# A change to a kernel

A Trainium2 kernel in raw Bass. Each change is traced through the code before it is run; then its result is given, and at the end why.

## The inputs

From the reference program:

~~~python
kernel_name = 'mk_decoder_postln_d1_seqx_r4_9bbc1a'
~~~

The reference program's inputs, by name, type and shape:

~~~text
x: float32 [8, 256, 512]
ctx_512: float32 [8, 256, 128]
L0_attn_Wq: float32 [512, 512]
L0_attn_Wk: float32 [512, 128]
L0_attn_Wv: float32 [512, 128]
L0_attn_Wo: float32 [512, 512]
L0_xattn_Wq: float32 [512, 512]
L0_xattn_Wkv_expand: float32 [1024, 128]
L0_xattn_Wout: float32 [512, 512]
L0_ffn_amp_w: float32 [512, 512]
L0_ffn_amp_b: float32 [512]
L0_ffn_ph_w: float32 [512, 512]
L0_ffn_ph_b: float32 [512]
L0_ffn_ent_w: float32 [2, 512, 2048]
L0_ffn_ent_b: float32 [2, 2048]
L0_ffn_ent_pw: float32 [2, 2048, 512]
L0_ffn_ent_pb: float32 [2, 512]
L0_ffn_path_w: float32 [2, 2, 512, 512]
L0_ffn_path_b: float32 [2, 2, 512]
L0_ffn_phase: float32 [2, 2, 512]
L0_ffn_ln3_g: float32 [2, 512]
L0_ffn_ln3_b: float32 [2, 512]
L0_ffn_ln4_g: float32 [2, 512]
L0_ffn_ln4_b: float32 [2, 512]
~~~

## The kernel

This version passes the check below. Parts that the changes do not touch are left out, as marked.

~~~python
from contextlib import ExitStack
import concourse.bass as bass
from concourse import mybir
F32 = mybir.dt.float32
F32R = mybir.dt.float32r
BF16 = mybir.dt.bfloat16
ALU = mybir.AluOpType
ACT = mybir.ActivationFunctionType
AX = mybir.AxisListType
P = 128
B, S, D = 8, 256, 512
L = 128
NH, HD = 16, 32
NKV = 4
KT = D // P
TT = S // P
HG = P // HD
NG = NH // HG
EW = 4 * D
ET = EW // P
NL, NP = 2, 2
BT = 4
NB = B * S // (BT * P)
EPS = 1e-5
SCALE = HD ** -0.5
MASKED = -1e30
SQRT_HALF = 0.5 ** 0.5
PI = 3.141592653589793
MOD_LINKS = 8
KV = NKV * HD
OFF_K = 0
OFF_V = OFF_K + KT * KV
OFF_Q = OFF_V + KT * KV
OFF_CKV = OFF_Q + KT * D
OFF_WO = OFF_CKV + 2 * D
OFF_CQ = OFF_WO + KT * D
OFF_COUT = OFF_CQ + KT * D
W_ATT = OFF_COUT + KT * D
OFF_AMP, OFF_PH = 0, KT * D
OFF_ENT = [2 * KT * D, 4 * KT * D]
OFF_PATH = [3 * KT * D, 5 * KT * D]
W_FFN = 6 * KT * D
class Plan:
    def __init__(self, full, drained, s_hi=None):
        self.full, self.drained = full + [s_hi], drained + [None]
        self.base = [1] * len(self.full)
        self.count = [0] * len(self.full)
        self.per = [0] * len(self.full)
        self.at = {}
        self.ring = 0
    def after(self, it=0):
        p = Plan(self.full[:-1], self.drained[:-1], self.full[-1])
        p.base = [b + it * n + c for b, n, c in zip(self.base, self.per, self.count)]
        p.ring = self.ring
        return p
    def loop(self):
        self.per = list(self.count)
        return self
    def take(self, name, bank):
        self.count[bank] += 1
        self.at[name] = (bank, self.count[bank])
    def take_hi(self, name):
        self.take(("hi", name), len(self.full) - 1)
    def bank(self, name):
        return self.at[name][0]
    def value(self, it, name):
        bank, k = self.at[name]
        return it * self.per[bank] + (self.base[bank] + k)
    def begin(self, eng):
        for sem in self.full + self.drained:
            if sem is not None:
                eng.sem_inc(sem, 1)
class Banks:
    def __init__(self, eng, plan, it):
        self.eng, self.plan, self.it = eng, plan, it
    def wait_free(self, name):
        self.eng.wait_ge(self.plan.drained[self.plan.bank(name)], self.plan.value(self.it, name) - 1)
    def wait_full(self, name):
        self.eng.wait_ge(self.plan.full[self.plan.bank(name)], self.plan.value(self.it, name))
    def wait_hi(self, name):
        self.wait_full(("hi", name))
    def wait_drained(self, name):
        self.eng.wait_ge(self.plan.drained[self.plan.bank(name)], self.plan.value(self.it, name))
    def filled(self, name, ins):
        ins.then_inc(self.plan.full[self.plan.bank(name)], 1)
    def drain(self, name, ins):
        ins.then_inc(self.plan.drained[self.plan.bank(name)], 1)
def groups_of(cross, nxt):
    return (list(range(NG)) if cross else []) + (list(range(NG, 2 * NG)) if nxt else [])
def schedule(cross, nxt, proj):
    n = len(groups_of(cross, nxt))
    ev = []
    if cross:
        ev += [("ck", 0), ("ck", 1), ("wo", 0), ("wo", 1)]
    if nxt:
        ev += [("sv", 0), ("sv", 1)]
    if cross:
        ev += [("x1t", 0)]
    if nxt:
        ev += [("sq", 1)]
    if cross:
        ev += [("x1t", 1)]
    if nxt:
        ev += [("sq", 2)]
    if cross:
        ev += [("cq", 0), ("cq", 1)]
    for i in range(n + 2):
        ev.append(("step", i))
        if i == 0 and cross:
            ev += [("cq", 2), ("cq", 3), ("ck", 2), ("ck", 3)] + [("cv", t) for t in range(TT)]
        if i == 0 and nxt:
            ev.append(("sq", 3))
        if i == 0 and not cross:
            ev.append(("weights", 0))
        if i == 1 and not cross:
            ev.append(("weights", 1))
        if i == n - 2 and cross and nxt:
            ev.append(("wout", 0))
        if i == n - 1 and cross and nxt:
            ev.append(("wout", 1))
        if i == n and proj:
            ev.append(("sk", 0))
    if cross and not nxt:
        ev += [("wout", 0), ("wout", 1)]
    if proj:
        ev.append(("sq", 0))
    return ev
N_RING = 5
T_BANKS, O_BANK = (5, 6), 7
SPLIT = ("sk", "sq", "ck", "x1t", "cq")
def attention_plan(plan, cross, nxt, proj):
    def ring(name):
        plan.take(name, plan.ring % N_RING)
        plan.ring += 1
    n = len(groups_of(cross, nxt))
    for kind, i in schedule(cross, nxt, proj):
        if kind == "step":
            if i < n:
                for j in range(HG):
                    ring(("S", i, j))
            for js in ((0, 1), (2, 3)):
                if 1 <= i <= n:
                    for j in js:
                        plan.take(("T", i - 1, j), T_BANKS[j % 2])
                if i >= 2 and js[0] == 0:
                    plan.take(("O", i - 2), O_BANK)
        elif kind != "weights":
            ring((kind, i))
            if kind in SPLIT:
                plan.take_hi((kind, i))
    return plan
def wait_alone(eng, sem, value, s_passed):
    eng.wait_ge(sem, value)
    eng.sem_inc(s_passed, 1)
def split_products(t, out, lhs, rhs, kts, first=True, last=True):
    for n, k in enumerate(kts):
        for m, (a, b) in enumerate(((0, 0), (0, 1), (1, 0))):
            ins = t.matmul(out, lhs(a, k), rhs(b, k), start=first and n == 0 and m == 0,
                           stop=last and n == len(kts) - 1 and m == 2, skip_group_check=True)
    return ins
def build(nc, A):
    with ExitStack() as whole:
        def sem(name):
            return whole.enter_context(nc.semaphore(name))
        def sb(ctx, name, shape, dt=F32):
            return ctx.enter_context(nc.sbuf_tensor(name, shape, dt))
        banks = [whole.enter_context(nc.psum_tensor(f"bank{i}", [P, 512], F32)) for i in range(8)]
# ... lines 168 to 172 left out
        with ExitStack() as ctx:
            W = sb(ctx, "w_ffn", [P, 2, W_FFN], F32R)
# ... lines 175 to 180 left out
def attention_phase(nc, ctx, sb, sem, A, banks, x2, ident, s_const, s_passed):
    W = sb(ctx, "w_att", [P, 2, W_ATT], F32R)
# ... lines 183 to 188 left out
    sv = sb(ctx, "sv", [P, TT, KV])
    cqT = sb(ctx, "cqT", [P, 2, NG, S], F32R)
    ckT = sb(ctx, "ckT", [P, 2, NG, S], F32R)
    cv = sb(ctx, "cv", [P, TT, D])
    PW = S // 2 + S
    RING = 2 * HG
# ... lines 195 to 210 left out
    ident16 = sb(ctx, "ident16", [P, P], BF16)
    mask16 = sb(ctx, "mask16", [P, 2, P], BF16)
# ... lines 213 to 226 left out
    PRO = [("sk", 0), ("sq", 0)]
# ... lines 228 to 231 left out
    FIRST, LOOP, SECOND_LAST, LAST = (0, 1, 1), (1, 1, 1), (1, 1, 0), (1, 0, 0)
# ... lines 233 to 241 left out
    def every_iteration(eng, body):
        body(-1, plan_first, *FIRST)
        with eng.Fori(0, B - 2) as b:
            body(b, plan_loop, *LOOP)
        body(B - 2, plan_6, *SECOND_LAST)
        body(B - 1, plan_7, *LAST)
    def group_number(b, groups, i):
        return b * (2 * NG) + (NG + groups[i] + 1)
    x2f = x2[:, :, :].rearrange("p t d -> p (t d)")
# ... lines 251 to 261 left out
    KEYS, QUERIES, VALUES = 1, 1 + KT, 2 + KT
    LOTS = [(0, KEYS), (KEYS, VALUES), (VALUES, VALUES + 6), (VALUES + 6, len(pieces))]
    with nc.Block() as block:
        @block.sync
        def _(q):
# ... lines 267 to 269 left out
            def load(what, b):
                dst, src, s_ = {"xT": (xT_raw[:, :, :], xT_of, s_xT), "ctx": (ctx_raw[:, :], ctx_of, s_ctx),
                                "x": (xres[:, :, :], x_of, s_x)}[what]
                q.dma_start(dst, src[b]).then_inc(s_, 16)
            def load_weights(n):
                _, dst, src = matrices[n]
                k = dst.shape[1] // src.shape[1]
                q.dma_start(dst.rearrange("p (k n) -> p k n", k=k), src.rearrange("(k p) n -> p k n", p=P)).then_inc(s_wraw[n], 16)
# ... lines 278 to 286 left out
            load("x", 0)
            def next_loads(b, last):
                wait_alone(q, s_cs, b + 1, s_passed)
                load("ctx", b + 1)
                if not last:
                    wait_alone(q, s_xs, b + 2, s_passed)
                    load("xT", b + 2)
                wait_alone(q, s_norm, b * (2 * TT) + 2 * TT, s_passed)
                load("x", b + 1)
            with q.Fori(0, B - 2) as b:
# ... lines 297 to 299 left out
        def _(g):
            plan_pro.begin(g)
            g.memset(ident[:, :], 0.0).then_inc(s_const, 1)
            g.memset(ident16[:, :], 0.0).then_inc(s_const, 1)
            g.memset(mask16[:, :, :], 0.0).then_inc(s_const, 1)
            g.memset(half[:, :], -0.5).then_inc(s_const, 1)
            g.wait_ge(s_const, 4)
            for m in (ident, ident16):
                g.affine_select(out=m[:, :], in_=m[:, :], compare_op=ALU.not_equal, fill=1.0, base=0,
                                pattern=[[-1, P]], channel_multiplier=1).then_inc(s_const, 1)
            g.affine_select(out=mask16[:, :, :], in_=mask16[:, :, :], compare_op=ALU.is_ge, fill=MASKED, base=0,
                            pattern=[[0, 2], [-1, P]], channel_multiplier=1).then_inc(s_const, 1)
            def split(hi, lo, raw, s_h, s_l, n):
                g.tensor_scalar(hi, raw, 1.0, 1.0, ALU.mult, ALU.mult).then_inc(s_h, 1)
                g.wait_ge(s_h, n)
                g.tensor_tensor(lo, raw, hi.bitcast(F32), ALU.subtract).then_inc(s_l, 1)
            def split_x(b):
                wait_alone(g, s_xT, b * 16 + 16, s_passed)
                split(xT[:, 0, :, :], xT[:, 1, :, :], xT_raw[:, :, :], s_xh, s_xs, b)
            def split_ctx(b):
                wait_alone(g, s_ctx, b * 16 + 16, s_passed)
                split(ctxT[:, 0, :], ctxT[:, 1, :], ctx_raw[:, :], s_ch, s_cs, b + 1)
            def body(b, plan, cross, nxt, proj):
                k = Banks(g, plan, b)
                groups = groups_of(cross, nxt)
                def copies(i):
                    n = group_number(b, groups, i)
                    wait_alone(g, s_rden, n, s_passed)
                    src = rden[:, i % 2, :, :].rearrange("p (j o) t -> p t j o", o=1).broadcast_to([P, TT, HG, HD])
                    g.tensor_scalar(rwide[:, i % 2, :, :].rearrange("p t (j d) -> p t j d", j=HG), src, 1.0, 1.0, ALU.mult, ALU.mult).then_inc(s_wide, 1)
                def split_output(i):
                    k.wait_drained(("O", i))
                    g.sem_inc(s_passed, 1)
                    oT = oT_cross if groups[i] < NG else oT_self
                    t = groups[i] % NG
                    split(oT[:, 0, t, :], oT[:, 1, t, :], o32[:, i % 2, :], s_oh, s_os, group_number(b, groups, i))
                def rstd_of(ai, i):
                    n = b * (2 * TT) + (ai * TT + i + 1)
                    wait_alone(g, s_agg, n, s_passed)
                    g.tensor_scalar(rstd[:, i, 0:1], mv[:, i, 1:2], EPS, None, ALU.add).then_inc(s_var, 1)
                    g.wait_ge(s_var, n)
                    g.tensor_tensor(rstd[:, i, 1:2], rstd[:, i, 0:1], half[:, :], ALU.pow).then_inc(s_rstd, 1)
                for kind, i in schedule(cross, nxt, proj):
                    if kind == "wo":
                        rstd_of(0, i)
                    elif kind == "wout":
                        rstd_of(1, i)
                    elif kind == "step":
                        if 1 <= i <= len(groups):
                            copies(i - 1)
                        if i >= 2:
                            split_output(i - 2)
                    elif (kind, i) == ("sq", KT - 1) and proj:
                        k.wait_full((kind, i))
                        split_x(b + 2)
                        if not cross:
                            split_ctx(0)
                    elif (kind, i) == ("cv", TT - 1) and nxt:
                        k.wait_full((kind, i))
                        split_ctx(b + 1)
            every_iteration(g, body)
        @block.scalar
        def _(s):
            def weights(lot):
                for n, off, raw in pieces[slice(*lot)]:
                    s.wait_ge(s_wraw[n], 16)
                    s.activation(W[:, 0, off:off + D], raw, ACT.Copy).then_inc(s_whi, 1)
            def hi(k, name, out, scale=1.0):
                k.wait_full(name)
                src = banks[k.plan.bank(name)][:, 0:512 if len(out.shape) == 3 else S]
                if len(out.shape) == 3:
                    src = src.rearrange("p (k s) -> p k s", k=KT)
                s.activation(out, src, ACT.Copy, scale=scale).then_inc(s_hi, 1)
            def values(k, name, out):
                k.wait_full(name)
                k.drain(name, s.activation(out, banks[k.plan.bank(name)][:, 0:out.shape[1]], ACT.Copy))
            def projection(k, kind, i):
                if kind == "sk":
                    hi(k, (kind, i), skT[:, 0, :])
                elif kind == "sq":
                    hi(k, (kind, i), sqT[:, 0, i, :], SCALE)
                elif kind == "ck":
                    hi(k, (kind, i), ckT[:, 0, i, :])
                elif kind == "cq":
                    hi(k, (kind, i), cqT[:, 0, i, :], SCALE)
                elif kind == "x1t":
                    hi(k, (kind, i), x1T[:, 0, :, i * P:(i + 1) * P])
                elif kind == "sv":
# ... lines 388 to 396 left out
            projection(k, "sq", 0)
            def body(b, plan, cross, nxt, proj):
                k = Banks(s, plan, b)
                groups = groups_of(cross, nxt)
                def step(i):
                    if 1 <= i <= len(groups):
                        k.wait_full(("T", i - 1, 0))
                        k.drain(("T", i - 1, 0), s.activation(probT[:, ((i - 1) % 2) * HG, :], banks[plan.bank(("T", i - 1, 0))][:, 0:PW], ACT.Copy))
                    if i >= len(groups):
                        return
                    for j in range(HG):
                        slot = (i % 2) * HG + j
                        s.wait_ge(s_max, b * (2 * NG * HG) + (NG + groups[i]) * HG + j + 1)
                        bank = banks[plan.bank(("S", i, j))]
                        s.activation(prob[:, slot, 0:P], bank[:, 0:P], ACT.Exp, bias=nmax[:, slot, 0:1], accum_out=den[:, i % 2, j, 0:1])
                        k.drain(("S", i, j), s.activation(prob[:, slot, P:PW], bank[:, P:PW], ACT.Exp, bias=nmax[:, slot, 1:2],
                                                          accum_out=den[:, i % 2, j, 1:2]))
                for kind, i in schedule(cross, nxt, proj):
                    if kind == "step":
                        step(i)
                    elif kind == "weights":
                        weights(LOTS[2 + i])
                    else:
                        projection(k, kind, i)
            every_iteration(s, body)
        @block.vector
        def _(v):
            def weights(lot):
                for i in range(*lot):
                    _, off, raw = pieces[i]
                    v.wait_ge(s_whi, i + 1)
                    v.tensor_tensor(W[:, 1, off:off + D], raw, W[:, 0, off:off + D].bitcast(F32), ALU.subtract).then_inc(s_wlo, 1)
            def lo(k, name, hi, out, scale=1.0):
                k.wait_hi(name)
                src = banks[k.plan.bank(name)][:, 0:512 if len(out.shape) == 3 else S]
                if len(out.shape) == 3:
                    src = src.rearrange("p (k s) -> p k s", k=KT)
                k.drain(name, v.scalar_tensor_tensor(out, src, scale, hi.bitcast(F32), ALU.mult, ALU.subtract))
            def projection(k, kind, i):
                if kind == "sk":
                    lo(k, (kind, i), skT[:, 0, :], skT[:, 1, :])
                elif kind == "sq":
                    lo(k, (kind, i), sqT[:, 0, i, :], sqT[:, 1, i, :], SCALE)
                elif kind == "ck":
                    lo(k, (kind, i), ckT[:, 0, i, :], ckT[:, 1, i, :])
                elif kind == "cq":
                    lo(k, (kind, i), cqT[:, 0, i, :], cqT[:, 1, i, :], SCALE)
                elif kind == "x1t":
                    lo(k, (kind, i), x1T[:, 0, :, i * P:(i + 1) * P], x1T[:, 1, :, i * P:(i + 1) * P])
            v.wait_ge(s_x0, 1)
            v.tensor_tensor(xT[:, 1, :, :], xT_raw[:, :, :], xT[:, 0, :, :].bitcast(F32), ALU.subtract).then_inc(s_xs, 1)
            weights(LOTS[0])
            k = Banks(v, plan_pro, 0)
            weights(LOTS[1])
            projection(k, "sk", 0)
            projection(k, "sq", 0)
            def body(b, plan, cross, nxt, proj):
                k = Banks(v, plan, b)
                groups = groups_of(cross, nxt)
                def maxima(i, j):
                    slot = (i % 2) * HG + j
                    k.wait_full(("S", i, j))
                    bank = banks[plan.bank(("S", i, j))]
                    v.tensor_reduce(nmax[:, slot, 0:1], bank[:, 0:P], AX.X, ALU.max, negate=True)
                    v.tensor_reduce(nmax[:, slot, 1:2], bank[:, P:PW], AX.X, ALU.max, negate=True).then_inc(s_max, 1)
                def probT_tile(i, j):
                    k.wait_full(("T", i, j))
                    k.drain(("T", i, j), v.tensor_copy(probT[:, (i % 2) * HG + j, :], banks[plan.bank(("T", i, j))][:, 0:PW]))
                def reciprocals(i):
                    k.wait_drained(("S", i, HG - 1))
                    v.reciprocal(rden[:, i % 2, :, :], den[:, i % 2, :, :]).then_inc(s_rden, 1)
                def output(i):
                    n = group_number(b, groups, i)
                    k.wait_full(("O", i))
                    bank = banks[plan.bank(("O", i))]
                    v.tensor_copy(rT[:, i % 2, :], bank[:, S:2 * S]).then_inc(s_rT, 1)
                    v.wait_ge(s_rT, n)
                    if i >= 2:
                        v.wait_ge(s_os, n - 2)
                    k.drain(("O", i), v.tensor_tensor(o32[:, i % 2, :], bank[:, 0:S], rT[:, i % 2, :], ALU.mult))
                def step(i):
                    n = len(groups)
                    if i < n:
                        maxima(i, 0)
                    if 1 <= i <= n:
                        probT_tile(i - 1, 1)
                    if i < n:
                        for j in range(1, HG):
                            maxima(i, j)
                    if 1 <= i <= n:
                        reciprocals(i - 1)
                    if i >= 2:
                        output(i - 2)
                    if 1 <= i <= n:
                        probT_tile(i - 1, 2)
                        probT_tile(i - 1, 3)
                def add_and_measure(ai, i):
                    name, n = (("wo", "wout")[ai], i), b * (2 * TT) + (ai * TT + i + 1)
                    k.wait_full(name)
                    if ai == 0:
                        v.wait_ge(s_x, b * 16 + 16)
                    else:
                        v.wait_ge(s_norm, b * (2 * TT) + (i + 1))
                    k.drain(name, v.tensor_tensor(xres[:, i, :], banks[plan.bank(name)][:, :], xres[:, i, :], ALU.add))
                    k.wait_drained(name)
                    v.bn_stats(stats[:, i, :], xres[:, i, :]).then_inc(s_bn, 1)
                    wait_alone(v, s_bn, n, s_passed)
                    v.bn_aggr(mv[:, i, :], stats[:, i, :]).then_inc(s_agg, 1)
                def normalise(ai, i, out):
                    v.wait_ge(s_rstd, b * (2 * TT) + (ai * TT + i + 1))
                    v.tensor_scalar(out, xres[:, i, :], mv[:, i, 0:1], rstd[:, i, 1:2], ALU.subtract, ALU.mult).then_inc(s_norm, 1)
                ready = None
                for kind, i in schedule(cross, nxt, proj):
                    if kind == "step":
                        step(i)
                    elif kind == "weights":
                        weights(LOTS[2 + i])
                    elif kind == "wo":
                        add_and_measure(0, i)
                        normalise(0, i, xres[:, i, :])
# ... lines 517 to 525 left out
            every_iteration(v, body)
            v.wait_ge(s_norm, B * 2 * TT)
        @block.tensor
        def _(t):
            def feature_major(k, name, w, src, kts):
                k.wait_free(name)
                k.filled(name, split_products(t, banks[k.plan.bank(name)][:, 0:S], w, src, kts))
            def token_major(k, name, src, w, kts, width):
                k.wait_free(name)
                k.filled(name, split_products(t, banks[k.plan.bank(name)][:, 0:width], src, w, kts))
            def weight(off, h, row, first, n):
                return W[:, h, off + row * D + first:off + row * D + first + n]
            def projection(k, kind, i):
                name, tok = (kind, i), slice(i * P, (i + 1) * P)
                if kind == "sk":
                    feature_major(k, name, lambda h, c: W[:, h, OFF_K + c * KV:OFF_K + (c + 1) * KV], lambda h, c: xT[:, h, c, :], range(KT))
                elif kind == "sv":
                    token_major(k, name, lambda h, c: xT[:, h, c, tok], lambda h, c: W[:, h, OFF_V + c * KV:OFF_V + (c + 1) * KV], range(KT), KV)
                elif kind == "sq":
                    feature_major(k, name, lambda h, c: weight(OFF_Q, h, c, i * P, P), lambda h, c: xT[:, h, c, :], range(KT))
                elif kind == "ck":
                    feature_major(k, name, lambda h, c: weight(OFF_CKV, h, 0, i * P, P), lambda h, c: ctxT[:, h, :], [0])
                elif kind == "cv":
                    token_major(k, name, lambda h, c: ctxT[:, h, tok], lambda h, c: weight(OFF_CKV, h, 1, 0, D), [0], D)
                elif kind == "cq":
                    feature_major(k, name, lambda h, c: weight(OFF_CQ, h, c, i * P, P), lambda h, c: x1T[:, h, c, :], range(KT))
            k = Banks(t, plan_pro, 0)
            t.wait_ge(s_xs, 1)
            t.wait_ge(s_wlo, KEYS)
            projection(k, "sk", 0)
            t.wait_ge(s_wlo, QUERIES)
            projection(k, "sq", 0)
            t.wait_ge(s_wlo, VALUES)
            t.wait_ge(s_const, 7)
            def body(b, plan, cross, nxt, proj):
                k = Banks(t, plan, b)
                groups = groups_of(cross, nxt)
                def scores(i):
                    g = groups[i] % NG
                    qT, kT = (cqT, lambda h: ckT[:, h, g, :]) if groups[i] < NG else (sqT, lambda h: skT[:, h, :])
                    if groups[i] < NG:
                        k.wait_drained(("cq", g))
                        k.wait_drained(("ck", g))
                    elif g > 0:
                        k.wait_drained(("sq", g))
                    bank = [banks[plan.bank(("S", i, j))] for j in range(HG)]
                    for j in range(HG):
                        k.wait_free(("S", i, j))
                        diag = bank[j][:, :].rearrange("p (a b c) -> p a b c", a=2, b=2)[:, :, 0, :]
                        t.matmul(diag, ident16[:, :], mask16[:, :, :], start=True, stop=False, skip_group_check=True)
                    for qt in range(TT):
                        for m, (x, y) in enumerate(((0, 0), (0, 1), (1, 0))):
                            for j in range(HG):
                                rows = slice(HD * j, HD * (j + 1))
                                ins = t.matmul(bank[j][:, P * qt:P * qt + P * (qt + 1)], qT[rows, x, g, qt * P:(qt + 1) * P],
                                               kT(y)[rows, 0:P * (qt + 1)], start=False, stop=qt == TT - 1 and m == 2, skip_group_check=True)
                                if qt == TT - 1 and m == 2:
                                    k.filled(("S", i, j), ins)
                def transposes(i, j):
                    k.wait_drained(("S", i, j))
                    k.wait_free(("T", i, j))
                    bank = banks[plan.bank(("T", i, j))]
                    for c in range(3):
                        ins = t.transpose(bank[:, c * P:(c + 1) * P], prob[:, (i % 2) * HG + j, c * P:(c + 1) * P], ident[:, :])
                    k.filled(("T", i, j), ins)
                def outputs(i):
                    g = groups[i] % NG
                    k.wait_free(("O", i))
                    bank = banks[O_BANK]
                    for j in range(HG):
                        k.wait_drained(("T", i, j))
                    for kt in range(2):
                        for j in range(HG):
                            v_ = cv[:, kt, HD * (HG * g + j):HD * (HG * g + j + 1)] if groups[i] < NG else sv[:, kt, HD * j:HD * (j + 1)]
                            t.matmul(bank[HD * j:HD * (j + 1), kt * P:S], v_, probT[:, (i % 2) * HG + j, kt * S:S + kt * P],
                                     start=kt == 0, stop=kt == 1, skip_group_check=True)
                    t.wait_ge(s_wide, group_number(b, groups, i))
                    for qt in range(TT):
                        ins = t.transpose(bank[:, S + qt * P:S + (qt + 1) * P], rwide[:, i % 2, qt, :], ident[:, :])
                    k.filled(("O", i), ins)
                def project_out(ai, i):
                    name, off, oT = ((("wo", i), OFF_WO, oT_self), (("wout", i), OFF_COUT, oT_cross))[ai]
                    k.wait_free(name)
                    for c in range(KT):
                        if i == 0:
                            t.wait_ge(s_os, b * (2 * NG) + (ai * NG + c + 1))
                        ins = split_products(t, banks[plan.bank(name)][:, :], lambda h, c: oT[:, h, c, i * P:(i + 1) * P],
                                             lambda h, c: weight(off, h, c, 0, D), [c], first=c == 0, last=c == KT - 1)
                    k.filled(name, ins)
                for kind, i in schedule(cross, nxt, proj):
                    if kind == "step":
                        if i < len(groups):
                            scores(i)
                        if 1 <= i <= len(groups):
                            transposes(i - 1, 0)
                            transposes(i - 1, 1)
                        if i >= 2:
                            outputs(i - 2)
                        if 1 <= i <= len(groups):
                            transposes(i - 1, 2)
                            transposes(i - 1, 3)
                    elif kind == "wo":
                        project_out(0, i)
                    elif kind == "wout":
                        project_out(1, i)
                    elif kind == "x1t":
                        t.wait_ge(s_norm, b * (2 * TT) + (i + 1))
                        k.wait_free((kind, i))
                        for c in range(KT):
                            ins = t.transpose(banks[plan.bank((kind, i))][:, c * P:(c + 1) * P], xres[:, i, c * P:(c + 1) * P], ident[:, :])
                        k.filled((kind, i), ins)
                    elif kind != "weights":
# ... lines 638 to 642 left out
                        if (kind, i) == ("cq", 0):
                            for u in range(TT):
                                k.wait_drained(("x1t", u))
                        projection(k, kind, i)
            every_iteration(t, body)
def fusion_phase(nc, ctx, sb, sem, A, banks, W, bias, x2, xT, ident, s_passed):
    R, HR = 4, 2
# ... lines 650 to 656 left out
    NM = NP * KT
    mod = sb(ctx, "mod", [P, NL * NM])
    turns = sb(ctx, "turns", [P, NL * NM])
    diag = t32[:, :, :].rearrange("p z (c j) -> p (z c) j", j=P)
# ... lines 661 to 680 left out
    MOD_BANKS = (KT + 1, KT + 2)
    layers = W[:, :, 2 * KT * D:].rearrange("p h (l z c) -> p h l z c", l=NL, z=2)
    gates = W[:, :, 0:2 * KT * D].rearrange("p h (l c) -> p h l c", l=2)
    SUM_LINKS = 3 + 3 * KT
    AUX = 2 * KT
    FIN = 3 * KT
    AHEAD = {s_lo.name: R, s_prod.name: R, s_tile.name: 1, s_acc.name: 1, s_t32.name: 1}
    ahead = lambda s_: AHEAD[s_.name]
    def own(k):
        return slice(k * P, (k + 1) * P)
    with nc.Block() as block:
# ... lines 692 to 695 left out
                def load(kt):
                    wait_alone(q, s_lo, l * ET + (kt + 1 - R + ahead(s_lo)), s_passed)
                    wait_alone(q, s_prod, l * ET + (kt + 1 - R + ahead(s_prod)), s_passed)
                    q.dma_start(raw[:, kt % R, 0, :], A["ent_wT"][l, kt * P:(kt + 1) * P, :]).then_inc(s_raw[kt % R], 16)
                    q.dma_start(raw[:, kt % R, 1, :], A["ent_pw"][l, kt * P:(kt + 1) * P, :]).then_inc(s_raw[kt % R], 16)
                def load_aux(n):
                    if n < 2:
                        wait_alone(q, s_t32, l * KT + ahead(s_t32), s_passed)
                    elif n - 2 < KT:
                        wait_alone(q, s_wlo, l * (2 * KT) + (n - 1), s_passed)
                    else:
                        wait_alone(q, s_t32, l * KT + (n - 1 - KT + ahead(s_t32)), s_passed)
                    if n < KT:
                        q.dma_start(aux[:, n % 2, 0, :], A["gate_w"][l, n * P:(n + 1) * P, :]).then_inc(s_aux[n % 2], 16)
                    else:
                        k = n - KT
                        q.dma_start(aux[:, n % 2, :, :], A["path_w"][l, :, k * P:(k + 1) * P, :].rearrange("w p d -> p w d")).then_inc(s_aux[n % 2], 16)
# ... lines 713 to 746 left out
        def _(s):
# ... lines 748 to 753 left out
            with s.Fori(0, NL) as l:
                def finished(z, k):
                    if z:
                        s.wait_ge(s_t32, l * KT + (k + 1 + ahead(s_t32)))
                    else:
                        s.wait_ge(full[k], l + 2)
                    s.activation(layers[:, 0, l, z, k * D:(k + 1) * D], t32[:, k % 2, :] if z else banks[k][:, :], ACT.Copy).then_inc(s_whi, 1)
                for kt in range(ET):
                    s.wait_ge(s_raw[kt % R], l * (32 * ET // R) + 32 * (kt // R + 1))
# ... lines 763 to 777 left out
        def _(v):
            links = {}
            def link(ins, sem_, before=0):
                links[sem_.name] = links.get(sem_.name, 0) + 1
                ins.then_inc(sem_, 1)
                v.wait_ge(sem_, before + links[sem_.name])
            for i in range(BT):
# ... lines 785 to 787 left out
                if i == 0:
                    M = 1.5 * 2 ** 23
# ... lines 790 to 799 left out
            with v.Fori(0, NL) as l:
                def spread():
                    col = mod[:, :].rearrange("p (l c o) -> p l c o", l=NL, o=1)[:, l, :, :].broadcast_to([P, NM, P])
                    v.wait_ge(s_wlo, l * (2 * KT) + 1)
                    one = ident[:, :].rearrange("p (o j) -> p o j", o=1).broadcast_to([P, NM, P])
                    v.tensor_tensor(diag[:, :, :], one, col, ALU.mult).then_inc(s_diag, 1)
                def path_bias():
                    v.wait_ge(s_small, l * 32 + 32)
                    v.wait_ge(s_mfull, l + 1)
                    for w in range(NP):
                        link(v.tensor_tensor(pbias[:, w, :], pbias[:, w, :], banks[MOD_BANKS[w]][:, :], ALU.mult), s_sum, l * SUM_LINKS)
                    link(v.tensor_tensor(bias[:, 2 * l + 1, :], pbias[:, 0, :], pbias[:, 1, :], ALU.add), s_sum, l * SUM_LINKS)
                def lo_of_path(k):
                    v.wait_ge(s_whi, l * FIN + (KT + k + 1))
                    v.tensor_tensor(layers[:, 1, l, 1, k * D:(k + 1) * D], t32[:, k % 2, :],
                                    layers[:, 0, l, 1, k * D:(k + 1) * D].bitcast(F32), ALU.subtract).then_inc(s_wlo, 1)
                def path(k):
                    n = KT + k
                    v.wait_ge(s_aux[n % 2], l * (16 * AUX // 2) + 16 * (n // 2 + 1))
                    a = aux[:, n % 2, :, :]
                    for w in range(NP):
                        link(v.tensor_tensor(a[:, w, :], a[:, w, :], banks[MOD_BANKS[w]][:, :], ALU.mult), s_sum, l * SUM_LINKS)
                    link(v.tensor_tensor(a[:, 0, own(k)], a[:, 0, own(k)], ident[:, :], ALU.add), s_sum, l * SUM_LINKS)
                    if k >= 2:
                        v.wait_ge(s_wlo, l * (2 * KT) + (KT + k - 1))
                    v.tensor_tensor(t32[:, k % 2, :], a[:, 0, :], a[:, 1, :], ALU.add).then_inc(s_t32, 1)
                def gate_lo(n):
                    v.wait_ge(s_whi, l * FIN + (n + 1))
                    v.tensor_tensor(gates[:, 1, l, n * D:(n + 1) * D], aux[:, n % 2, 0, :],
                                    gates[:, 0, l, n * D:(n + 1) * D].bitcast(F32), ALU.subtract).then_inc(s_wlo, 1)
# ... lines 830 to 850 left out
        def _(t):
# ... lines 852 to 855 left out
            with t.Fori(0, NL) as l:
# ... lines 857 to 877 left out
                t.wait_ge(drained[KT], l + 1)
                t.matmul(banks[KT][:, :], ones[:, :], acc[:, :], start=True, stop=True).then_inc(full[KT], 1)
def ffn_order(last):
    UN = 2 * NL * BT
    order = [("mm", 0), ("mm", 1)]
    for u in range(2, UN + 2):
        if u < UN:
            order.append(("mm", u))
        if not last and u == 2:
            order += [("xt", i) for i in range(BT)]
        if u - 2 < UN - BT:
            order.append(("tr", u - 2))
    return order + ([] if last else [(w, m) for m in range(KT) for w in ("ph", "amp")])
def ffn_phase(nc, ctx, sb, sem, A, banks, W, bias, x2, xT, ident, s_passed):
    BS = BT * P
    UN = 2 * NL * BT
# ... lines 894 to 898 left out
    HT = 4
# ... lines 900 to 902 left out
    NCOL = 2 * KT + 2 * (2 * NL - 1) * KT
# ... lines 904 to 926 left out
    LN = UN + BT
    plan_pro = Plan(full, drained)
    def ring(plan, names):
        for name in names:
            plan.take(name, plan.ring % 8)
            plan.ring += 1
        return plan
# ... lines 934 to 937 left out
    def every_block(eng, body):
        with eng.Fori(0, NB - 1) as b:
            body(b, plan_body, False)
        body(NB - 1, plan_last, True)
    def gain(s, k):
        c = 2 * KT + 2 * KT * s + k
        return cols[:, c:c + 1]
    def shift(s, k):
        c = 2 * KT + 2 * KT * s + KT + k
        return cols[:, c:c + 1]
    with nc.Block() as block:
# ... lines 949 to 956 left out
            def body(b, plan, load):
                if load:
                    Banks(q, plan, b).wait_full(("xt", BT - 1))
                    q.sem_inc(s_passed, 1)
                    q.dma_start(xb[:, :, :], blocks[:, b + 2, :, :]).then_inc(s_xb, 16)
                for i in range(BT):
                    wait_alone(q, s_fin, b * BT + (i + 1), s_passed)
                    q.dma_start(out[b * BT + i], y[:, i, :]).then_inc(s_out, 16)
# ... lines 965 to 970 left out
        def _(g):
# ... lines 972 to 977 left out
            g.wait_ge(s_ln, 32)
            def body(b, plan, last):
                def rstd_of(n):
                    i = (n - 1) % BT
                    m = b * LN + n
                    wait_alone(g, s_agg, m, s_passed)
                    g.tensor_scalar(rstd[:, i, 0:1], mv[:, i, 1:2], EPS, None, ALU.add).then_inc(s_var, 1)
                    g.wait_ge(s_var, m)
                    g.tensor_tensor(rstd[:, i, 1:2], rstd[:, i, 0:1], nhalf[:, :], ALU.pow).then_inc(s_rstd, 1)
                def lo(u):
                    i = u % BT
                    g.wait_ge(s_hhi, b * (UN - BT) + (u + 1))
                    g.tensor_tensor(hT[:, 1, :, i * P:(i + 1) * P], ht[:, u % HT, :, :],
                                    hT[:, 0, :, i * P:(i + 1) * P].bitcast(F32), ALU.subtract).then_inc(s_hlo, 1)
                def residual(i):
                    x = x2[:, b * BT + i, :]
                    g.tensor_tensor(x, x, lnb[:, :], ALU.add).then_inc(s_res, 1)
                spare = (0, 1, UN - 2, UN - 1)
                for u in range(UN):
                    if 2 <= u < UN - BT + 2:
                        lo(u - 2)
                    rstd_of(u + 1)
                    if u in spare:
                        residual(spare.index(u))
                for i in range(BT):
                    rstd_of(UN + i + 1)
            every_block(g, body)
        @block.scalar
        def _(s):
            s.wait_ge(s_c, 4)
            s.wait_ge(s_cols, 16)
            def x2T_hi(k, i):
                k.wait_full(("xt", i))
                bank = banks[k.plan.bank(("xt", i))][:, :].rearrange("p (k s) -> p k s", k=KT)
                s.activation(xT[:, 0, :, i * P:(i + 1) * P], bank, ACT.Copy).then_inc(s_hi, 1)
# ... lines 1013 to 1027 left out
            gates(Banks(s, plan_pro, 0), 0)
            def body(b, plan, last):
                k = Banks(s, plan, b)
                def hT_of(u):
                    k.wait_full(("tr", u))
                    if u >= HT:
                        s.wait_ge(s_hlo, b * (UN - BT) + (u - HT + 1))
                    bank = banks[plan.bank(("tr", u))]
                    for c in range(KT):
                        ins = s.activation(ht[:, u % HT, c, :], bank[:, c * P:(c + 1) * P], ACT.Identity,
                                           bias=shift(u // BT, c), scale=gain(u // BT, c))
                    k.drain(("tr", u), ins)
                    k.wait_drained(("tr", u))
                    i = u % BT
                    s.activation(hT[:, 0, :, i * P:(i + 1) * P], ht[:, u % HT, :, :], ACT.Copy).then_inc(s_hhi, 1)
                for kind, n in ffn_order(last):
                    if kind == "tr":
                        hT_of(n)
                    elif kind == "xt":
                        x2T_hi(k, n)
                if not last:
                    gates(k, b + 1)
            every_block(s, body)
        @block.vector
        def _(v):
            v.wait_ge(s_cols, 16)
            v.tensor_scalar(half_ampb[:, :], cols[:, 0:KT], 0.5, None, ALU.mult).then_inc(s_c, 1)
            def x2T_lo(k, i, n):
                v.wait_ge(s_hi, n)
                bank = banks[k.plan.bank(("xt", i))][:, :].rearrange("p (k s) -> p k s", k=KT)
                k.drain(("xt", i), v.tensor_tensor(xT[:, 1, :, i * P:(i + 1) * P], bank, xT[:, 0, :, i * P:(i + 1) * P].bitcast(F32), ALU.subtract))
            def h0(k, block, m):
                n = block * KT + (m + 1)
                k.wait_drained(("amp", m))
                v.wait_ge(s_sin, n)
                v.scalar_tensor_tensor(wave[:, m % 2, :], amp[:, m % 2, :], 1.0, wave[:, m % 2, :], ALU.add, ALU.mult).then_inc(s_h0, 1)
                v.wait_ge(s_h0hi, n)
                v.scalar_tensor_tensor(hT[:, 1, m, :], wave[:, m % 2, :], SQRT_HALF, hT[:, 0, m, :].bitcast(F32), ALU.mult, ALU.subtract).then_inc(s_h0lo, 1)
            k = Banks(v, plan_pro, 0)
            for m in range(KT):
                h0(k, 0, m)
            def body(b, plan, last):
                k = Banks(v, plan, b)
                def statistics(i, n):
                    v.bn_stats(stats[:, i, :], y[:, i, :]).then_inc(s_bn, 1)
                    wait_alone(v, s_bn, b * LN + n, s_passed)
                    v.bn_aggr(mv[:, i, :], stats[:, i, :]).then_inc(s_agg, 1)
                def normalise(i, n, s_done):
                    v.wait_ge(s_rstd, b * LN + n)
                    v.tensor_scalar(y[:, i, :], y[:, i, :], mv[:, i, 0:1], rstd[:, i, 1:2], ALU.subtract, ALU.mult).then_inc(s_done, 1)
                def unit(u):
                    s_, i = divmod(u, BT)
                    k.wait_full(("mm", u))
                    if s_ == 0:
                        v.wait_ge(s_out, b * (16 * BT) + 1)
                    k.drain(("mm", u), v.tensor_tensor(y[:, i, :], banks[plan.bank(("mm", u))][:, :], bias[:, s_, :], ALU.add))
                    if u >= 1:
                        normalise((u - 1) % BT, u, s_norm)
                    k.wait_drained(("mm", u))
                    statistics(i, u + 1)
                def finish(i):
                    n = b * BT + (i + 1)
                    v.wait_ge(s_norm, b * UN + (UN - BT + i + 1))
                    v.tensor_tensor(y[:, i, :], y[:, i, :], lng[:, :], ALU.mult).then_inc(s_g, 1)
                    v.wait_ge(s_g, n)
                    v.wait_ge(s_res, n)
                    v.tensor_tensor(y[:, i, :], y[:, i, :], x2[:, b * BT + i, :], ALU.add).then_inc(s_sum, 1)
                    v.wait_ge(s_sum, n)
                    statistics(i, UN + i + 1)
                for kind, n in ffn_order(last):
                    if kind == "mm":
                        unit(n)
                    elif kind == "xt":
                        x2T_lo(k, n, b * BT + (n + 1))
                normalise(BT - 1, UN, s_norm)
                for i in range(BT):
                    finish(i)
                    if i >= 1:
                        normalise(i - 1, UN + i, s_fin)
                    if not last:
                        h0(k, b + 1, i)
                normalise(BT - 1, UN + BT, s_fin)
            every_block(v, body)
        @block.tensor
        def _(t):
            def x2T(k, i):
                k.wait_free(("xt", i))
                for c in range(KT):
                    ins = t.transpose(banks[k.plan.bank(("xt", i))][:, c * P:(c + 1) * P], xb[:, i, c * P:(c + 1) * P], ident[:, :])
                k.filled(("xt", i), ins)
            def gate(k, name, m):
                off = {"amp": OFF_AMP, "ph": OFF_PH}[name]
                k.wait_free((name, m))
                k.filled((name, m), split_products(t, banks[k.plan.bank((name, m))][:, :],
                                                   lambda h, c: W[:, h, off + c * D + m * P:off + c * D + (m + 1) * P],
                                                   lambda h, c: xT[:, h, c, :], range(KT)))
            k = Banks(t, plan_pro, 0)
            for m in range(KT):
                gate(k, "ph", m)
                gate(k, "amp", m)
            def body(b, plan, last):
                k = Banks(t, plan, b)
                def mm(u, cs):
                    s_, i = divmod(u, BT)
                    off = (OFF_ENT, OFF_PATH)[s_ % 2][s_ // 2]
                    if cs[0] == 0:
                        k.wait_free(("mm", u))
                    ins = split_products(t, banks[plan.bank(("mm", u))][:, :], lambda h, c: hT[:, h, c, i * P:(i + 1) * P],
                                         lambda h, c: W[:, h, off + c * D:off + (c + 1) * D], cs, first=cs[0] == 0, last=cs[-1] == KT - 1)
                    if cs[-1] == KT - 1:
                        k.filled(("mm", u), ins)
                def transpose_norm(u):
                    t.wait_ge(s_norm, b * UN + (u + 1))
                    k.wait_free(("tr", u))
                    for c in range(KT):
                        ins = t.transpose(banks[plan.bank(("tr", u))][:, c * P:(c + 1) * P], y[:, u % BT, c * P:(c + 1) * P], ident[:, :])
                    k.filled(("tr", u), ins)
                for c in range(KT):
                    t.wait_ge(s_h0lo, b * KT + (c + 1))
                    for u in (0, 1):
                        mm(u, [c])
                for kind, n in ffn_order(last):
                    if kind == "mm" and n >= 2:
                        if n >= BT:
                            t.wait_ge(s_hlo, b * (UN - BT) + (n - BT + 1))
                        mm(n, list(range(KT // 2)))
                        if n == 2 and not last:
                            t.wait_ge(s_xb, b * 16 + 16)
                            for i in range(BT):
                                x2T(k, i)
                        if n - 2 < UN - BT:
                            transpose_norm(n - 2)
                        mm(n, list(range(KT // 2, KT)))
                    elif kind in ("ph", "amp"):
                        if (kind, n) == ("ph", 0):
                            for i in range(BT):
                                k.wait_drained(("xt", i))
                        gate(k, kind, n)
# ... lines 1166 to 1172 left out
    wo = a["attn_Wo"].reshape(NKV, NH // NKV, HD, D).transpose(1, 0, 2, 3).reshape(D, D)
# ... lines 1174 to 1198 left out
def kernel(**inputs):
    import concourse.bacc as bacc
    from concourse.bass_utils import run_bass_kernel_spmd
    nc = bacc.Bacc("TRN2", target_bir_lowering=False, num_devices=1)
    arrays = layout(inputs)
    A = {n: nc.dram_tensor(f"in_{n}", v.shape, mybir.dt.from_np(v.dtype), kind="ExternalInput").ap() for n, v in arrays.items()}
    A["out"] = nc.dram_tensor("out", (B, S, D), F32, kind="ExternalOutput").ap()
    build(nc, A)
    r = run_bass_kernel_spmd(nc, [{f"in_{n}": v for n, v in arrays.items()}], core_ids=[0])
    return r.results[0]["out"]
~~~

## The check

Each version is built for the chip and then run in the instruction-level simulator with its race detector on. The run must end, and the outputs must be finite and agree with the reference within bounds. A version can fail by a data race, a semaphore race, a deadlock, NaN or inf, wrong values, a read of memory that it has not written, or a refusal by the build. The simulator fills memory that was never written with NaN and refuses most reads of bytes that still belong to an earlier tile.

## Change 1, to the kernel above

~~~diff
--- before.py
+++ after.py
@@ -89,37 +89,20 @@
     return (list(range(NG)) if cross else []) + (list(range(NG, 2 * NG)) if nxt else [])
 def schedule(cross, nxt, proj):
     n = len(groups_of(cross, nxt))
-    ev = []
     if cross:
-        ev += [("ck", 0), ("ck", 1), ("wo", 0), ("wo", 1)]
-    if nxt:
-        ev += [("sv", 0), ("sv", 1)]
-    if cross:
-        ev += [("x1t", 0)]
-    if nxt:
-        ev += [("sq", 1)]
-    if cross:
-        ev += [("x1t", 1)]
-    if nxt:
-        ev += [("sq", 2)]
-    if cross:
-        ev += [("cq", 0), ("cq", 1)]
+        ev = [("ck", 0), ("ck", 1), ("wo", 0), ("wo", 1)] + ([("sq", 1)] if nxt else []) + [("ck", 2), ("x1t", 0)]
+        ev += ([("sq", 2), ("sv", 0)] if nxt else []) + [("x1t", 1)] + ([("sv", 1)] if nxt else []) + [("ck", 3), ("cq", 0), ("cq", 1)]
+        after = {0: [("cq", 2)], 1: [("cq", 3), ("cv", 0), ("cv", 1)]}
+        if nxt:
+            after[0] += [("sq", 3)]
+            after[6], after[7] = [("wout", 0)], [("wout", 1)]
+    else:
+        ev = [("sv", 0), ("sv", 1), ("sq", 1), ("sq", 2)]
+        after = {0: [("sq", 3), ("weights", 0)], 1: [("weights", 1)]}
+    if proj:
+        after[n] = [("sk", 0)]
     for i in range(n + 2):
-        ev.append(("step", i))
-        if i == 0 and cross:
-            ev += [("cq", 2), ("cq", 3), ("ck", 2), ("ck", 3)] + [("cv", t) for t in range(TT)]
-        if i == 0 and nxt:
-            ev.append(("sq", 3))
-        if i == 0 and not cross:
-            ev.append(("weights", 0))
-        if i == 1 and not cross:
-            ev.append(("weights", 1))
-        if i == n - 2 and cross and nxt:
-            ev.append(("wout", 0))
-        if i == n - 1 and cross and nxt:
-            ev.append(("wout", 1))
-        if i == n and proj:
-            ev.append(("sk", 0))
+        ev += [("step", i)] + after.get(i, [])
     if cross and not nxt:
         ev += [("wout", 0), ("wout", 1)]
     if proj:
@@ -339,6 +322,8 @@
                     g.tensor_scalar(rstd[:, i, 0:1], mv[:, i, 1:2], EPS, None, ALU.add).then_inc(s_var, 1)
                     g.wait_ge(s_var, n)
                     g.tensor_tensor(rstd[:, i, 1:2], rstd[:, i, 0:1], half[:, :], ALU.pow).then_inc(s_rstd, 1)
+                last_of_x = [(kind, i) for kind, i in schedule(cross, nxt, proj) if kind == "sv" or kind == "sq" and i > 0][-1:]
+                last_of_x = last_of_x[0] if last_of_x else None
                 for kind, i in schedule(cross, nxt, proj):
                     if kind == "wo":
                         rstd_of(0, i)
@@ -349,7 +334,7 @@
                             copies(i - 1)
                         if i >= 2:
                             split_output(i - 2)
-                    elif (kind, i) == ("sq", KT - 1) and proj:
+                    elif proj and (kind, i) == last_of_x:
                         k.wait_full((kind, i))
                         split_x(b + 2)
                         if not cross:
@@ -478,10 +463,11 @@
                     n = len(groups)
                     if i < n:
                         maxima(i, 0)
+                        maxima(i, 1)
                     if 1 <= i <= n:
                         probT_tile(i - 1, 1)
                     if i < n:
-                        for j in range(1, HG):
+                        for j in range(2, HG):
                             maxima(i, j)
                     if 1 <= i <= n:
                         reciprocals(i - 1)
@@ -560,27 +546,30 @@
             def body(b, plan, cross, nxt, proj):
                 k = Banks(t, plan, b)
                 groups = groups_of(cross, nxt)
+                def query_tile(bank, qT, kT, g, qt, heads):
+                    for x, y in ((0, 0), (0, 1), (1, 0)):
+                        last = []
+                        for j in heads:
+                            rows = slice(HD * j, HD * (j + 1))
+                            last.append(t.matmul(bank[j][:, P * qt:P * qt + P * (qt + 1)], qT[rows, x, g, qt * P:(qt + 1) * P],
+                                                 kT(y)[rows, 0:P * (qt + 1)], start=False, stop=qt == TT - 1 and (x, y) == (1, 0), skip_group_check=True))
+                    return last
                 def scores(i):
                     g = groups[i] % NG
                     qT, kT = (cqT, lambda h: ckT[:, h, g, :]) if groups[i] < NG else (sqT, lambda h: skT[:, h, :])
-                    if groups[i] < NG:
-                        k.wait_drained(("cq", g))
-                        k.wait_drained(("ck", g))
-                    elif g > 0:
-                        k.wait_drained(("sq", g))
+                    own = [plan.bank(("S", i, j)) for j in range(HG - 1)]
+                    for name in ([("cq", g), ("ck", g)] if groups[i] < NG else [("sq", g)] if g > 0 else []):
+                        if plan.bank(name) not in own:
+                            k.wait_drained(name)
                     bank = [banks[plan.bank(("S", i, j))] for j in range(HG)]
-                    for j in range(HG):
-                        k.wait_free(("S", i, j))
-                        diag = bank[j][:, :].rearrange("p (a b c) -> p a b c", a=2, b=2)[:, :, 0, :]
-                        t.matmul(diag, ident16[:, :], mask16[:, :, :], start=True, stop=False, skip_group_check=True)
-                    for qt in range(TT):
-                        for m, (x, y) in enumerate(((0, 0), (0, 1), (1, 0))):
-                            for j in range(HG):
-                                rows = slice(HD * j, HD * (j + 1))
-                                ins = t.matmul(bank[j][:, P * qt:P * qt + P * (qt + 1)], qT[rows, x, g, qt * P:(qt + 1) * P],
-                                               kT(y)[rows, 0:P * (qt + 1)], start=False, stop=qt == TT - 1 and m == 2, skip_group_check=True)
-                                if qt == TT - 1 and m == 2:
-                                    k.filled(("S", i, j), ins)
+                    for heads in (range(HG - 1), [HG - 1]):
+                        for j in heads:
+                            k.wait_free(("S", i, j))
+                            diag = bank[j][:, :].rearrange("p (a b c) -> p a b c", a=2, b=2)[:, :, 0, :]
+                            t.matmul(diag, ident16[:, :], mask16[:, :, :], start=True, stop=False, skip_group_check=True)
+                        query_tile(bank, qT, kT, g, 0, heads)
+                    for j, ins in enumerate(query_tile(bank, qT, kT, g, 1, range(HG))):
+                        k.filled(("S", i, j), ins)
                 def transposes(i, j):
                     k.wait_drained(("S", i, j))
                     k.wait_free(("T", i, j))
@@ -594,6 +583,9 @@
                     bank = banks[O_BANK]
                     for j in range(HG):
                         k.wait_drained(("T", i, j))
+                    if g == 0:
+                        for kt in range(TT):
+                            k.wait_drained(("cv" if groups[i] < NG else "sv", kt))
                     for kt in range(2):
                         for j in range(HG):
                             v_ = cv[:, kt, HD * (HG * g + j):HD * (HG * g + j + 1)] if groups[i] < NG else sv[:, kt, HD * j:HD * (j + 1)]
~~~

### Trace

**Step 1. The diff, hunk by hunk.**
- `schedule`: reorders the projections. `ck` 2 and 3 and `sq` 1 move earlier. `sv` is interleaved with `x1t`. `cq` 3 and both `cv` move behind step 1. This touches ring banks 0 to 4 and their `full`/`drained` counts, and `s_hi`.
- GpSimd body: `last_of_x` replaces the literal `("sq", KT - 1)` as trigger of `split_x`. Touches `xT`.
- Vector `step`: `maxima(i, 1)` moves ahead of `probT_tile(i - 1, 1)`. Touches `nmax`, `s_max`.
- Tensor `scores`: new `query_tile`. A projection wait is skipped when its bank is in `own`. Heads 0 to 2 start before head 3's bank is free.
- Tensor `outputs`: adds `wait_drained` on `cv` or `sv` when `g == 0`.

**Step 2. Does each schedule hold the same events, and does the loop return to the same ring position?**
For (1,1,1) the prefix is ck0, ck1, wo0, wo1, sq1, ck2, x1t0, sq2, sv0, x1t1, sv1, ck3, cq0, cq1, which is 14 takes. Step 0 takes 4, then cq2 and sq3; step 1 takes 4, then cq3, cv0, cv1. Steps 2 to 7 take 24. wout0, wout1, sk0 and sq0 take 4. The sum is 14+4+2+4+3+24+2+2 = 55.
The old order gives 12+4+7+28+2+2 = 55, and 55 mod 5 is 0.
The prologue takes 2 and (0,1,1) takes 4+16+1+2 = 23; the loop starts at bank 0. Every ring bank is taken 11 times per trip, so fixed bank indices stay valid over the trips.
With proj, `after[n]` is `after[4]` or `after[8]` and overwrites neither `after[6]` nor `after[7]`. In the last iteration n is 4, `after` holds keys 0 and 1, and `wout` follows the loop as before.

**Step 3. Banks in the loop.**
ck0 0, ck1 1, wo0 2, wo1 3, sq1 4, ck2 0, x1t0 1, sq2 2, sv0 3, x1t1 4, sv1 0, ck3 1, cq0 2, cq1 3. S(0) has 4,0,1,2; cq2 3, sq3 4; S(1) has 0,1,2,3; cq3 4, cv0 0, cv1 1; S(2) has 2,3,4,0; S(3) has 1,2,3,4.

**Step 4. Can a skipped wait let a score matmul read an unwritten or half-written `cqT`, `ckT` or `sqT`?**
At i=0, `own` is {4,0,1}. cq0 (bank 2) is waited explicitly. ck0 (bank 0) is skipped, but `wait_free(("S", 0, 1))` asks `drained[0]` for every earlier take there, ck0, ck2 and sv1 included.
At i=1, `own` is {0,1,2}: ck1 is covered by S(1,1), and cq1 is waited.
At i=2, `own` is {2,3,4}: cq2 (3) is covered by S(2,1), and ck2 (0) is waited.
At i=3, `own` is {1,2,3}: ck3 is covered by S(3,0), and cq3 (4) is waited.
Heads 0 to 2 all pass their `wait_free` before the first `query_tile`; head 3's bank is rightly excluded by `range(HG - 1)`. The drain is on the vector's low-half write, which itself followed `wait_hi`, so both halves are covered. For self groups sq1 to sq3 precede steps 5 to 7 and the same argument applies.
For self group 0, from the loop's second trip on, sk0 and sq0 sat in banks 3 and 4 at the previous trip's end, and the free waits for wo1 and sq1 cover them; in the loop's first trip they sat in banks 1 and 2, and the free waits for ck1 and wo0 cover them. In the first iteration sk0 is bank 0 and sq0 bank 1; sv0 takes bank 0 and sv1 bank 1, covering both.

**Step 5. Does splitting the heads disturb accumulation?**
Each bank receives its mask with `start=True` first, over columns 0:128 and 256:384. Query tile 0 adds into 0:128. Tile 1 writes 128:384, where 128:256 has clear bits and overwrites on (0,0). The Trainium skill's PSUM page states this add-or-overwrite rule. Head 3's clear touches only its own bank, and four successive ring takes are four distinct banks. Each row tile has its own bank; the full-array mask uses all rows, including head 3's.
`last` is rebuilt for each (x, y), so the returned list is the four (1,0) matmuls, and `enumerate` pairs it with j 0 to 3. Each `full` increment rides on the final matmul of its own bank. The hard-coded tile 1 matches TT = 2.

**Step 6. Vector order: deadlock or overwrite?**
Tensor fills all of S(i) before transposes of i-1, so `maxima(i, 1)` needs nothing that depends on `probT_tile(i - 1, 1)`. S(i) needs banks released by step i-1's exponentials, whose maxima all lie in the vector's step i-1. The transpose awaited inside that step follows scores(i-1), not scores(i). No cycle arises.
`nmax` slot (i%2)*4+1 was read by the exponential of i-2; tensor waited for `drained` of S(i-2,1) in transposes before scores(i). `s_max` still rises in order j = 0,1,2,3.

**Step 7. Moved values: who writes `cv` and `sv` before the read?**
outputs(0) runs in step 2, after cv0 and cv1 in the tensor stream, and now waits on both drains. outputs(4), with g = 0, waits on `sv`. Later groups follow in tensor order. Scalar reaches cv after its own step 1, which needs only tensor step 1, so the wait can be met. The lines dispatching these values on scalar are left out.
Overwriting: a scalar write of `cv`, `sv` or `ckT` follows `wait_full` of a projection issued after the prior trip's readers. The Trainium skill's TensorE page says matmuls start and end in program order, so those readers have finished.

**Step 8. Input buffers.**
`last_of_x` evaluates to `("sq", 3)` whenever proj is true; the last iteration gives an empty list and `None`, guarded by `proj`. All xT readers of that batch precede sq3 in tensor order.
`split_ctx(b + 1)` follows full of cv1, and ck3 now lies before it, so no `ctxT` reader remains. GpSimd now splits x before context; sync issues both loads in `next_loads` on conditions from earlier splits, so the swap cannot block.
The tensor waits for `s_xs` and `s_cs` are in left-out lines. ck0 remains the first ctxT reader and sk0 the first reader of a new xT, so moving sq1 ahead of sv0 exposes no new first reader.

**Step 9. The x1t and wo chain.**
x1t0 waits on `s_norm` from wo0's normalise, whose vector predecessors are ck0 and ck1 only. sq1 and ck2 need no normalised data. cq0 still waits for both x1t drains. wout0 and wout1 keep steps 6 and 7, so `s_os` counts are unchanged. The vector's `ready` handling is partly left out, but its surrounding event order around wout is the same.

**Step 10. Weighing.**
No fault was found. The riskiest new access is the early score matmul reading `cqT`/`ckT` without an explicit wait, closed by `k.wait_free(("S", i, j))` on the same bank for heads 0 to 2. The forecast is that the version passes; residual doubt rests in the left-out dispatch lines.

Verdict before the run: it passes the check (chance of passing: 90 in 100).

### Result

The version passed the check.

## Why change 1 passed

A near version failed with a data race:

~~~text
RaceCondition: Single-core race (core 0)
READ(cv) without proper synchronization with prior op WRITE(cv) which is Activation instruction #100, but this READ is only synchronized with Activation instructions through #99.
Prior Instruction I-693 : ACT Activation wait:S[s1_full1]>=R[Activation_tmp_688] out=[dt.float32@cv_set+512:[[1024, 128], [1, 512]]] in=[dt.float32@bank1_set:[[512, 128], [1, 512]], 0, 1, 0] func=ActivationFunctionType.Copy  update:S[s1_drained1]++1
[cut]
~~~

From that version to this one:

~~~diff
--- before.py
+++ after.py
@@ -584,4 +584,7 @@
                     for j in range(HG):
                         k.wait_drained(("T", i, j))
+                    if g == 0:
+                        for kt in range(TT):
+                            k.wait_drained(("cv" if groups[i] < NG else "sv", kt))
                     for kt in range(2):
                         for j in range(HG):
~~~

The weak place is the first read of `cv` in `outputs(0)`, now that both `cv` projections follow step 1. In the loop, cv0 takes bank 0 and cv1 bank 1; S(2) then takes banks 2, 3, 4, 0. Its `wait_free` on bank 0 covers cv0, but nothing before `outputs(0)` waits for cv1's drain of bank 1: `transposes(1, 1)` waits on that bank only for S(1,1), one count short of cv1. The scalar engine drains T(0,0) in its step 1, ahead of cv1's copy, so that wait does not cover cv1 either.

The near version lacks only the three lines at `if g == 0:`. Its message names this write: output `cv_set+512`, input `bank1_set`, update `s1_drained1`. The read was synchronized only through Activation #99, one short of #100; #99 is likely the cv0 copy. With the lines, `k.wait_drained(("cv" if groups[i] < NG else "sv", kt))` waits for both before the first matmul that reads `cv`; later groups follow in tensor order.

In the kernel before the change, both `cv` events stood after step 0, and S(1) took banks 3, 4, 0, 1, so its `wait_free` covered cv0 and cv1.

The rule, a cross-engine read needs a wait reaching its writer, comes from the message; the Trainium skill's overview agrees that engines synchronize only through semaphores.

On a chip. No chip run of this version is shown, and a pass in the simulator leaves that open.

The trace in hindsight. Step 7 decided it, by finding the added waits on both drains, though it never showed that bank 1 was otherwise uncovered. Step 7's "needs only tensor step 1" is false: scalar's step also waits `s_max` from the vector engine's maxima; no cycle follows. Step 10 called the `cqT`/`ckT` read the riskiest; the near run shows cv1's was open without its wait. The skipped projection waits of step 4 recount correctly, and the pass supports them. Step 7 partly rested on left-out scalar dispatch, step 8 on left-out tensor waits, step 9 on left-out `ready` handling; the pass settles those doubts for the simulator.

To carry over. When a producer moves later in a rotating-bank schedule, list the banks and counts waited on between it and its first consumer. If no wait on its own bank asks for its count or a later one, and no other wait reaches that write, the read needs one that does, such as an explicit drain wait.
